# A change to a kernel

A Trainium2 kernel in raw Bass. Each change is traced through the code before it is run; then its result is given, and at the end why.

## The inputs

The reference program's inputs, by name, type and shape:

~~~text
x: float32 [625, 768]
src: int32 [10000]
dst: int32 [10000]
edge_type_4: int32 [10000]
L0_gnn_W1: float32 [4, 768, 768]
L0_gnn_root1: float32 [768, 768]
L0_gnn_b1: float32 [768]
L0_gnn_W2: float32 [4, 768, 768]
L0_gnn_root2: float32 [768, 768]
L0_gnn_b2: float32 [768]
L0_gnn_W3: float32 [4, 768, 768]
L0_gnn_root3: float32 [768, 768]
L0_gnn_b3: float32 [768]
L1_gnn_W1: float32 [768, 768]
L1_gnn_b1: float32 [768]
L1_gnn_W2: float32 [768, 768]
L1_gnn_b2: float32 [768]
L2_gnn_W1: float32 [768, 1024]
L2_gnn_a_src1: float32 [4, 256]
L2_gnn_a_dst1: float32 [4, 256]
L2_gnn_b1: float32 [1024]
L2_gnn_g1: float32 [1024]
L2_gnn_be1: float32 [1024]
L2_gnn_Wr1: float32 [768, 1024]
L2_gnn_br1: float32 [1024]
L2_gnn_W2: float32 [1024, 768]
L2_gnn_a_src2: float32 [1, 768]
L2_gnn_a_dst2: float32 [1, 768]
L2_gnn_b2: float32 [768]
L2_gnn_g2: float32 [768]
L2_gnn_be2: float32 [768]
L2_gnn_Wr2: float32 [1024, 768]
L2_gnn_br2: float32 [768]
L3_gnn_W1: float32 [768, 768]
L3_gnn_a_src1: float32 [8, 96]
L3_gnn_a_dst1: float32 [8, 96]
L3_gnn_b1: float32 [768]
L3_gnn_W2: float32 [768, 768]
L3_gnn_a_src2: float32 [1, 768]
L3_gnn_a_dst2: float32 [1, 768]
L3_gnn_b2: float32 [768]
~~~

## The kernel

This version passes the check below. Parts that the changes do not touch are left out, as marked.

~~~python
from contextlib import ExitStack
import concourse.bass as bass
from concourse import mybir
F32 = mybir.dt.float32
F32R = mybir.dt.float32r
BF16 = mybir.dt.bfloat16
FP16 = mybir.dt.float16
I32 = mybir.dt.int32
I16 = mybir.dt.int16
ALU = mybir.AluOpType
ACT = mybir.ActivationFunctionType
AX = mybir.AxisListType
N = 625
D = 768
E = 10000
BP = 125
NB = N // BP
KC = D // 128
# ... lines 19 to 33 left out
HEADS2, C2 = 4, 256
HEADS3, C3 = 8, 96
# ... lines 36 to 43 left out
PIECES = [(0, 384), (384, 384)]
# ... lines 45 to 65 left out
        self.index = g.index + 1 if g else 0
# ... lines 67 to 81 left out
        self.head0 = g.head0 + g.heads if g else 0
        self.tile0 = g.tile0 + len(g.tiles) if g else 0
        self.unit0 = g.unit0 + len(g.units) if g else 0
# ... lines 85 to 89 left out
        self.end = chunk + (2 if residual else 1) * n * k
# ... lines 91 to 126 left out
Q2 = Attention(Q1, HEADS3, C3, KC, PIECES, False, BASE_L3, False,
# ... lines 128 to 154 left out
        self.ident = at("ident", [128, 128], F32, 0)
# ... lines 156 to 172 left out
        self.xh = at("xT_hi", [128, KC, NX], F32R, x)
        self.xl = at("xT_lo", [128, KC, NX], F32R, x + 15072)
# ... lines 175 to 211 left out
        self.first = edge("block_first_tile", [128, NB], F32, 7648)
# ... lines 213 to 225 left out
        self.before = at("strictly_before", [128, BP], BF16, tail + 3072)
# ... lines 227 to 251 left out
        self.resid = at("residual_product", [128, NB, HID], F32, ah + 35936)
        self.tiles = at("score_tiles", [128, 12, N], F32, ah + 56416)
        self.more = at("more_tiles", [128, 6, N], F32, x + 30144)
        self.elu = at("elu_exp", [128, 2, NB, C3], F32, ah + 56416 + 8 * 4 * N)
# ... lines 256 to 258 left out
        self.par = [at("par0", [128, HID], F32, h), at("par1", [128, HID], F32, tail),
                    None, at("par3", [128, HID], F32, x + 40000)]
# ... lines 261 to 289 left out
def program(nc, x, src, dst, etype, weights, rgcn_bias, gcn_bias, vec, out):
    ctx = ExitStack()
    with ctx:
        nc.disable_value_cache = True
        mem = Memory(nc)
        ps = ctx.enter_context(nc.psum_tensor("psum", [128, 8 * 512], F32))
        def sem(name):
            return ctx.enter_context(nc.semaphore(name))
# ... lines 298 to 340 left out
        turned = sem("turned")
        xT_hi_ready = sem("xT_hi_ready")
        xT_lo_ready = sem("xT_lo_ready")
# ... lines 344 to 381 left out
        def unit(k, m, i):
            return [(c, m) for c in range(i * (k // 2), (i + 1) * (k // 2))]
        def unit_out(t, u):
            return t[:, u[0][0]:u[-1][0] + 1, nodes(u[0][1])]
        def unit_in(b, u):
            return ps[:, b * 512:b * 512 + len(u) * BP].rearrange("p (c n) -> p c n", c=len(u))
# ... lines 388 to 391 left out
        RING_BANKS, WIDE_BANKS = [5, 6, 7], [7, 0, 1, 2, 3, 4]
# ... lines 393 to 439 left out
        cols_kept = sem("cols_kept")
# ... lines 441 to 443 left out
        tile_scored = sem("tile_scored")
# ... lines 445 to 451 left out
        part_done = sem("part_done")
        z_ready = sem("z_ready")
        part_read = sem("part_read")
        feat_biased = sem("feat_biased")
        br1_loaded = sem("br1_loaded")
        rows_added = sem("rows_added")
        bias_added = sem("bias_added")
        mask_done = sem("mask_done")
        mask_read = sem("mask_read")
# ... lines 461 to 466 stand in the diff
            while a < off + N:
                e = min(off + N, (a // 512 + 1) * 512)
                yield a, e, a - off, e - off
                a = e
        def row_col(q):
# ... lines 472 to 481 left out
        def scored(q, h, k):
            return q.source0 + h * NB + k + 1
# ... lines 484 to 489 left out
        def steep_row(q, h):
            a = pair_col(q, h, 0)
            return ps[0:BP, a:a + N]
        def flat_row(h):
            return mem.tiles[0:BP, 6 + h % 2, :]
        def turned_part(q, v, first, last):
            return bank(q.turn_banks[v % len(q.turn_banks)], (first - 4 * v) * BP, (last - 4 * v) * BP)
        def blocks(t):
# ... lines 498 to 503 stand in the diff
            a, width = q.units[u]
            return bank(q.out_bank(u), 0, width)
# ... lines 506 to 511 stand in the diff
            return mem.br1[0][0:BP, a:a + width] if a < HW else mem.br1[1][0:BP, a - HW:a - HW + width]
        def feat(q, m, h0=0, h1=None):
            v = mem.feat[0:BP, 0:NB * q.heads * q.w].rearrange("p (m h w) -> p m h w", m=NB, h=q.heads)
            return v[:, m, h0:q.heads if h1 is None else h1, 0:q.c]
        def feat_flat(q, m, a, e):
# ... lines 517 to 529 left out
        def in_steps(*stages):
            for step in range(NB + max(lag for _, lag in stages)):
                for stage, lag in stages:
                    if 0 <= step - lag < NB:
                        stage(step - lag)
        @block.sync
        def _(sp):
# ... lines 537 to 572 left out
        def _(pool):
# ... lines 574 to 604 left out
            def place_tiles():
                first, size = mem.first, mem.size_f
# ... lines 607 to 620 left out
                nc.gpsimd.tensor_scalar(mem.word_i[0:1, :], mem.word_f[0:1, :], 128.0, None, ALU.mult).then_inc(place_ready, 1)
            place_tiles()
            def split(c, slot, raw_slot, turn):
                pool.wait_ge(w_used, c - WRING + 1)
                pool.wait_ge(raw_loaded[raw_slot], 16 * turn)
                pool.sem_inc(pool_turn, 1)
                nc.gpsimd.tensor_copy(mem.wh[:, slot, :], mem.raw[:, raw_slot, :]).then_inc(w_hi_ready, 1)
                pool.wait_ge(w_hi_ready, c + 1)
                nc.gpsimd.tensor_tensor(mem.wl[:, slot, :], mem.raw[:, raw_slot, :],
                                        mem.wh[:, slot, :].bitcast(F32), ALU.subtract).then_inc(w_lo_ready, 1)
# ... lines 631 to 634 left out
            def split_lo(c0, c1):
                for c in range(c0, c1):
                    pool.wait_ge(w_hi_ready, c + 1)
                    nc.gpsimd.tensor_tensor(mem.wl[:, c % WRING, :], mem.raw[:, c % RAW, :],
                                            mem.wh[:, c % WRING, :].bitcast(F32), ALU.subtract).then_inc(w_lo_ready, 1)
# ... lines 640 to 652 left out
            def q1_feature_bias(m):
                pool.wait_ge(gemm_read, Q1.gemm0 + NB * len(Q1.pieces))
                f = feat_flat(Q1, m, 0, D)
                nc.gpsimd.tensor_tensor(f, f, mem.par[1][0:BP, 0:D], ALU.add).then_inc(feat_biased, 1)
            def q0_gain(b):
                pool.wait_ge(normed[2], b + 1)
                nc.gpsimd.tensor_tensor(dest0(b), dest0(b), mem.par[1][0:BP, :], ALU.mult).then_inc(gained, 1)
# ... lines 660 to 688 left out
            def skip_row(m):
                x = mem.xres[0:BP, m, :]
                nc.gpsimd.tensor_tensor(x, x, mem.par[3][0:BP, 0:D], ALU.add).then_inc(rows_added, 1)
# ... lines 692 to 695 left out
            def q1_gain(b):
                pool.wait_ge(normed[3], b + 1)
                nc.gpsimd.tensor_tensor(mem.xres[0:BP, b, :], mem.xres[0:BP, b, :], mem.par[0][0:BP, 0:D], ALU.mult
# ... lines 699 to 701 left out
            nc.gpsimd.tensor_tensor(mem.par[3][0:BP, 0:D], mem.par[3][0:BP, 0:D], mem.par0b[0:BP, :], ALU.add
# ... lines 703 to 710 left out
            split_to(Q1.end)
            pool.wait_ge(rows_added, 1 + NB)
            for b in range(NB):
                q1_residual(b)
                if b:
                    q1_gain(b - 1)
            split_to(Q1.end + 4)
# ... lines 718 to 728 stand in the diff
                r = mem.xres[0:BP, m, :]
                nc.gpsimd.tensor_tensor(r, r, mem.par[1][0:BP, 0:D], ALU.add).then_inc(res_biased, 1)
        @block.scalar
        def _(act):
            def turn_hi(u0, k, dst_hi, func, m, banks=RING_BANKS):
                for i in range(2):
                    act.wait_ge(turned, u0 + (2 * m + i + 1))
                    u = unit(k, m, i)
                    nc.scalar.activation(unit_out(dst_hi, u), unit_in(turn_bank(2 * m + i, banks), u), func
                                         ).then_inc(xT_hi_ready, 1)
            def read_sweep(s):
                act.wait_ge(sweep_done, s + 1)
                act.wait_ge(decoded, s * PER_SWEEP)
                nc.scalar.activation(mem.packed[0:BP, 0:4, 512:NC],
                                     bank(5).rearrange("p (m n) -> p m n", m=4)[:, :, 0:TAIL], ACT.Copy
                                     ).then_inc(sweep_read, 1)
                nc.scalar.activation(mem.packed[0:BP, 4, 512:NC], bank(6, 0, TAIL), ACT.Copy).then_inc(sweep_read, 1)
                for m in range(NB):
                    nc.scalar.activation(mem.packed[0:BP, m, 0:512], bank(m), ACT.Copy).then_inc(sweep_read, 1)
            def read_odd(s, m):
# ... lines 749 to 760 left out
                nc.scalar.activation(o, t, ACT.Copy, bias=-SNAP).then_inc(odd_ready, 1)
# ... lines 762 to 802 left out
            def counts_cast(r, m):
                act.wait_ge(decoded, (2 + r // 2) * PER_SWEEP + m + 1)
                p = span(m)
                nc.scalar.activation(mem.adj[r][0:p, m, :], mem.cnt[0:p, r, m, :], ACT.Copy).then_inc(adj_ready, 1)
            for m in range(NB):
                counts_cast(0, m)
            for i in range(H_LAYER):
# ... lines 810 to 815 left out
                if i == NB - 1:
                    nc.scalar.activation(mem.ctot[0:BP, :, :], mem.cnt[0:BP, 0, :, 0:N], ACT.Copy).then_inc(ctot_begun, 1)
# ... lines 818 to 821 left out
            def load_chunk(c):
# ... lines 823 to 825 left out
                if k == 0:
# ... lines 827 to 830 left out
                    for side in range(2):
                        act.dma_start(mem.pre_rows[:, n % 2, side, 0:width],
                                      vec[A_ROWS[i][side]][a:a + width].rearrange("(a n) -> a n", a=1)
                                      .to_broadcast([128, width])).then_inc(pre_rows_loaded[n % 2], 16)
# ... lines 835 to 896 left out
            def keep_row(h):
                act.wait_ge(row_sent, h + 1)
                a = row_col(Q0)
                nc.scalar.activation(kept_row(h), ps[0:BP, a:a + N], ACT.Copy, scale=1.0 - SLOPE).then_inc(row_kept, 1)
            def keep_columns(q, h):
                act.wait_ge(cols_turned, q.head0 + h - HEADS2 + 1)
                if q.by_head and h >= 2:
                    act.wait_ge(pair_sent, q.head0 + h - HEADS2 - 1)
                a = row_col(q)
                nc.scalar.activation(kept_columns(h)[:, 0:4 * BP], ps[0:2, a:a + 4 * BP], ACT.Copy)
                nc.scalar.activation(kept_columns(h)[:, 4 * BP:N], ps[0:2, a + 512:a + 512 + BP], ACT.Copy).then_inc(cols_kept, 1)
            def keep_flat(q, h):
                if apart(q, h):
                    act.wait_ge(flat_sent, h)
                else:
                    act.wait_ge(pair_sent, q.head0 + h - HEADS2 + 1)
                a = pair_col(q, h, 1)
                nc.scalar.activation(flat_row(h), ps[0:BP, a:a + N], ACT.Copy).then_inc(flat_kept, 1)
            def source_exps(q, h):
                for k in range(NB):
                    t = source_tile(q, h, k)
                    act.wait_ge(tile_scored, scored(q, h, k))
# ... lines 919 to 930 left out
            def feature_product(q):
                n = len(q.pieces)
                for g, bank_ in enumerate(q.banks[0:NB * n]):
# ... lines 934 to 936 left out
                    if g == NB - 1:
                        act.wait_ge(al_summed, q.index + 1)
# ... lines 939 to 953 left out
                    if g == NB - 1:
                        act.wait_ge(al_turned, q.index + 1)
                        nc.scalar.activation(mem.al[0:BP, :, 0:2 * q.heads],
                                             bank(7, 0, NB * 16).rearrange("p (m h) -> p m h", m=NB)[:, :, 0:2 * q.heads],
                                             ACT.Copy).then_inc(al_ready, 1)
# ... lines 959 to 979 left out
            def out_scaled(q, u, dest):
                act.wait_ge(z_ready, (u if q.index == 0 else len(Q0.units) + u // 2) + 1)
                act.wait_ge(part_done, q.unit0 + u + 1)
# ... lines 983 to 988 left out
                nc.scalar.activation(dest, bank(q.out_bank(u), 0, width), ACT.Copy, scale=z).then_inc(part_read, 1)
            def turn_hi_unit(u0, k, dst_hi, n, banks):
                act.wait_ge(turned, u0 + n + 1)
                u = unit(k, n // 2, n % 2)
                nc.scalar.activation(unit_out(dst_hi, u), unit_in(turn_bank(n, banks), u), ACT.Copy).then_inc(xT_hi_ready, 1)
            par = mem.par
# ... lines 995 to 1007 left out
            act.wait_ge(max_done, HEADS2 * NB)
# ... lines 1009 to 1017 left out
            def q0_read(j):
                h, b = Q0.tiles[j]
                if h == 0 and b >= 2:
                    act.wait_ge(layer_ready, b - 1)
# ... lines 1022 to 1038 left out
            act.wait_ge(layer_ready, NB)
# ... lines 1040 to 1052 left out
            for s in range(NB + 2):
# ... lines 1054 to 1056 left out
                elif s == NB:
                    split_hi(Q1.end + AHEAD)
                if 0 <= s - 2 < NB:
                    turn_hi(T_Q[2], KC, mem.xh, ACT.Copy, s - 2)
# ... lines 1061 to 1063 left out
                if s < NB:
                    q1_read(s, 1)
                    std(3)(s)
                    norm(3, x_res, x_res)(s)
            load_row("L3_gnn_b1", par[1], D)
# ... lines 1069 to 1078 stand in the diff
                    ins = nc.scalar.activation(strip(h)[:, m, :], head_out(h)[:, m, 0:C3], ACT.Copy,
                                               scale=mem.z[0:BP, m, h % 2:h % 2 + 1])
                ins.then_inc(part_read, 1)
            for h in range(HEADS3):
# ... lines 1083 to 1088 stand in the diff
                    source_exps(Q2, h + 1)
# ... lines 1090 to 1099 stand in the diff
                if s < NB:
                    std(5)(s)
                if s:
                    norm(5, x_nat, x_res)(s - 1)
        @block.vector
        def _(dve):
            steps = [0]
            def link(ins):
                steps[0] += 1
                ins.then_inc(vchain, 1)
                dve.wait_ge(vchain, steps[0])
            def turn_lo(u0, k, dst_hi, dst_lo, relu, m, banks=RING_BANKS):
                for i in range(2):
                    dve.wait_ge(xT_hi_ready, u0 + (2 * m + i + 1))
                    u = unit(k, m, i)
                    o, i_, h = (unit_out(dst_lo, u), unit_in(turn_bank(2 * m + i, banks), u),
                                unit_out(dst_hi, u).bitcast(F32))
                    if relu:
                        ins = nc.vector.scalar_tensor_tensor(o, i_, 0.0, h, ALU.max, ALU.subtract)
                    else:
                        ins = nc.vector.tensor_tensor(o, i_, h, ALU.subtract)
                    ins.then_inc(xT_lo_ready, 1)
# ... lines 1122 to 1130 left out
            nc.vector.tensor_tensor(mem.inside[0:BP, 1:NB - 1, :], mem.beyond[0:BP, 0:NB - 2, :],
                                    mem.beyond[0:BP, 1:NB - 1, :], ALU.subtract).then_inc(blocks_known, 1)
# ... lines 1133 to 1143 left out
            nc.vector.tensor_copy(mem.col_sums[0:ET, :], ps[0:ET, 0:NB]).then_inc(columns_ready, 1)
# ... lines 1145 to 1196 left out
            def decode(s, m):
# ... lines 1198 to 1201 left out
                if q == 0:
                    nc.vector.scalar_tensor_tensor(e_all, o_all, -float(BASE), v, ALU.mult, ALU.add).then_inc(decoded, 1)
# ... lines 1204 to 1221 left out
            def h_lo(i, m, u, scale=None):
# ... lines 1223 to 1225 left out
                if scale is None:
                    nc.vector.tensor_tensor(o, p, h, ALU.subtract).then_inc(h_lo_ready, 1)
# ... lines 1228 to 1292 left out
            def over_rows(n, t, a, e):
                dve.wait_ge(over_done, n + 1)
                v = t[96:BX, NB - 1, a:e]
                nc.vector.scalar_tensor_tensor(v, v.bitcast(F32), mem.keep[96:BX, :], ps[96:BX, 7 * 512:7 * 512 + e - a],
                                               ALU.mult, ALU.add).then_inc(over_read, 1)
# ... lines 1298 to 1307 left out
            def shift(n):
                def stage(m):
# ... lines 1310 to 1312 left out
                    nc.vector.scalar_tensor_tensor(mem.shift[0:BP, m:m + 1], mem.mv[0:BP, m, 0:1], -1.0, t,
                                                   ALU.mult, ALU.mult).then_inc(shift_ready[n], 1)
                return stage
            def lo(t, k=KC, relu=False, banks=RING_BANKS):
                dst = (mem.xh, mem.xl) if k == KC else (mem.xh8, mem.xl8)
                return lambda m: turn_lo(t, k, *dst, relu, m, banks)
# ... lines 1319 to 1323 left out
            def relation_sum(l, f, r, m):
# ... lines 1325 to 1337 left out
                nc.vector.scalar_tensor_tensor(o, bank(m, 0, HW), mem.inv[0:BP, r, m:m + 1], plus,
                                               ALU.mult, ALU.add).then_inc(out_read, 1)
# ... lines 1340 to 1351 left out
            def counts_with_loops(m):
# ... lines 1353 to 1357 left out
                nc.vector.tensor_tensor(v, v, mem.ident[0:BP, 0:BP], ALU.add).then_inc(loops_added, 1)
            def gcn_lo(m):
                dve.wait_ge(gcn_hi_ready, m + 1)
                nc.vector.tensor_tensor(mem.cl[0:BP, m, :], mem.cf[0:BP, m, :], mem.ch[0:BP, m, :].bitcast(F32),
                                        ALU.subtract).then_inc(gcn_lo_ready, 1)
            pre_n = [0]
            def weight_sum(raw, row, out):
# ... lines 1365 to 1368 left out
                return nc.vector.tensor_tensor_reduce(
                    out=mem.pre_out[:, n % 2, 0:raw.shape[-1]], in0=raw, in1=row, scale=1.0, scalar=0.0,
                    op0=ALU.mult, op1=ALU.add, accum_out=out).then_inc(pre_sums, 1)
# ... lines 1372 to 1413 left out
            def beside(l, f, i):
# ... lines 1415 to 1433 left out
                if l == 0 and f == 1:
# ... lines 1435 to 1438 left out
                    if i == 7:
                        dve.wait_ge(over_done, 2 * NREL + 1)
                        v = mem.dinv[96:BX, NB - 1:NB]
                        nc.vector.scalar_tensor_tensor(v, v, mem.keep[96:BX, :], ps[96:BX, 7 * 512:7 * 512 + 1],
                                                       ALU.mult, ALU.add).then_inc(over_read, 1)
# ... lines 1444 to 1487 left out
            dve.wait_ge(xT_lo_ready, 2 * UNITS)
            extra_columns()
            for l in range(1, RLAYERS):
# ... lines 1491 to 1496 left out
                if l < RLAYERS - 1:
                    in_steps((lambda m: root_sum(l, 1, m), 0),
                             (lo(l * UNITS + UNITS, relu=True, banks=WIDE_BANKS), 1))
                    dve.wait_ge(xT_lo_ready, (l + 2) * UNITS)
# ... lines 1501 to 1507 left out
            dve.wait_ge(xT_lo_ready, T_L1)
# ... lines 1509 to 1528 left out
            def gcn_sums(layer, f, m, plus):
                n = OUT_L1 + (layer * 2 + f) * NB + m + 1
                dve.wait_ge(out_done, n)
                nc.vector.scalar_tensor_tensor(x_nat(m, f * HW, (f + 1) * HW), bank(m, 0, HW), mem.dinv[0:BP, m:m + 1],
                                               plus, ALU.mult, ALU.add).then_inc(out_read, 1)
                return n
            for layer in range(2):
                for f in range(2):
# ... lines 1537 to 1546 left out
                    elif layer == 0:
                        in_steps((lambda m: gcn_sums(0, 1, m, mem.bias1[0:BP, 0, HW:D]), 0),
                                 (lo(T_L1, relu=True), 2))
                        dve.wait_ge(xT_lo_ready, T_L1 + UNITS)
# ... lines 1551 to 1562 left out
            def scores_begin(q):
                v = mem.feat[0:BP, 0:NB * q.heads * q.w].rearrange("p (h w) -> p h w", w=q.w)
                link(nc.vector.memset(v[:, :, q.c:q.w], 1.0))
                dve.wait_ge(al_ready, q.index + 1)
# ... lines 1567 to 1573 left out
            def largest(q, h, m):
# ... lines 1575 to 1577 left out
                elif m == 0:
                    dve.wait_ge(row_sent, q.head0 + h + 1)
# ... lines 1580 to 1587 left out
            def columns(q, h):
                dve.wait_ge(max_done, (q.head0 + h + 1) * NB)
# ... lines 1590 to 1596 left out
            def probs(q, tiles):
                cnt = mem.cnt_loop if q.loops else mem.ctot
                end = [i for i, part in enumerate(q.parts) if part[0] < q.turns_within(tiles)][-1] + 1
                for v, j, c0, c1 in q.parts[parts_made[q.index]:end]:
# ... lines 1601 to 1603 left out
                    if i >= 0 and c0 == 0:
                        if not q.by_head:
                            dve.wait_ge(part_done, q.unit0 + i + 1)
                        elif i % NB == NB - 1:
                            dve.wait_ge(part_done, q.unit0 + i // NB + 1)
# ... lines 1609 to 1611 left out
                    nc.vector.scalar_tensor_tensor(blocks(p_tile(q, j))[:, c0:c1, :], t, 1.0, cnt[0:BP, c0:c1, nodes(b)],
                                                   ALU.min, ALU.mult).then_inc(prob_ready, 1)
                parts_made[q.index] = max(parts_made[q.index], end)
            def score(q, h, k):
                if k == 0:
                    dve.wait_ge(pair_sent, q.head0 + h - HEADS2 + 1)
                    dve.wait_ge(flat_kept, q.head0 + h - HEADS2 + 1)
                    if q.by_head and h >= 2:
                        dve.wait_ge(part_done, q.unit0 + h - 1)
                nc.vector.scalar_tensor_tensor(source_tile(q, h, k), steep_row(q, h), mem.al_steep[0:BP, k, h:h + 1], flat_row(h),
                                               ALU.add, ALU.max).then_inc(tile_scored, 1)
            def finish(q, h, k):
                cnt, t = mem.cnt_loop if q.loops else mem.ctot, source_tile(q, h, k)
                dve.wait_ge(tile_exp, scored(q, h, k))
                nc.vector.scalar_tensor_tensor(t, t, 1.0, cnt[0:BP, k, 0:N], ALU.min, ALU.mult).then_inc(tile_ready, 1)
# ... lines 1627 to 1630 left out
            def inverse(z, sums, guard):
                if guard:
                    link(nc.vector.tensor_scalar(z, sums, 1e-16, None, ALU.add))
                    sums = z
                return nc.vector.reciprocal(z, sums)
            def lo_unit(u0, k, dst_hi, dst_lo, n, banks):
                dve.wait_ge(xT_hi_ready, u0 + n + 1)
                u = unit(k, n // 2, n % 2)
                nc.vector.tensor_tensor(unit_out(dst_lo, u), unit_in(turn_bank(n, banks), u), unit_out(dst_hi, u).bitcast(F32),
                                        ALU.subtract).then_inc(xT_lo_ready, 1)
            def q0_stat(b, f):
                dve.wait_ge(part_read, 4 * b + 2 * f + 2)
                return stat(b, f, dest0(b)[:, f * 512:(f + 1) * 512])
            def q0_out(b):
# ... lines 1645 to 1649 left out
                nc.vector.scalar_tensor_tensor(r, t, 0.0, r, ALU.max, ALU.add).then_inc(layer_ready, 1)
# ... lines 1651 to 1664 left out
            for j in range(4 * NB + 7):
                if j + 3 < 4 * NB:
                    steep_or_flat(Q0, j + 3)
                if j < 4 * NB:
                    h, b = Q0.tiles[j]
                    dve.wait_ge(part_done, j + 1)
                    inverse(mem.z[0:BP, b, h:h + 1], bank(Q0.out_bank(j), C2, C2 + 1), False).then_inc(z_ready, 1)
# ... lines 1672 to 1687 left out
            def q1_stat(b, half):
                dve.wait_ge(part_read, Q1.unit0 + 2 * b + half + 1)
# ... lines 1690 to 1703 left out
            for s in range(NB + 2):
                if s < NB:
                    dve.wait_ge(part_done, Q1.unit0 + 2 * s + 1)
                    inverse(mem.z[0:BP, s, 0:1], bank(Q1.out_bank(2 * s), HW, HW + 1), False).then_inc(z_ready, 1)
                    q1_stat(s, 0)
                if 0 <= s - 2 < NB:
                    turn_lo(T_Q[2], KC, mem.xh, mem.xl, False, s - 2)
# ... lines 1711 to 1714 left out
                    link(q1_stat(s, 1))
                    var(3, s)
                    shift(3)(s)
            def head_z(h):
                dve.wait_ge(part_done, Q2.unit0 + h + 1)
# ... lines 1720 to 1730 stand in the diff
                score(Q2, 0, k)
            for h in range(HEADS3):
                if h + 1 < HEADS3:
                    scores_of(Q2, h + 1)
                for k in range(NB):
# ... lines 1736 to 1751 stand in the diff
                t = mem.xn[0:BP, b, a:a + HW]
                dve.wait_ge(res_biased, b + 1)
                link(nc.vector.scalar_tensor_tensor(t, bank(Q3.out_bank(2 * b + half), 0, HW), mem.z[0:BP, b, 0:1],
                                                    x_res(b, a, a + HW), ALU.mult, ALU.add))
                dve.sem_inc(part_read, 1)
# ... lines 1757 to 1762 left out
            for s in range(NB):
                dve.wait_ge(part_done, Q3.unit0 + 2 * s + 1)
                link(inverse(mem.z[0:BP, s, 0:1], bank(Q3.out_bank(2 * s), HW, HW + 1), True))
# ... lines 1766 to 1772 left out
        def _(pe):
            def of(t):
                return lambda m, c: t[0:BP, m, c * 128:(c + 1) * 128]
            def turn(k, column, u0, m, banks=RING_BANKS):
                for i in range(2):
                    q = 2 * m + i
                    used = [p for p in range(q) if turn_bank(p, banks) == turn_bank(q, banks)]
                    if used:
                        pe.wait_ge(xT_lo_ready, u0 + used[-1] + 1)
                    b = turn_bank(q, banks) * 512
                    for j, (c, _) in enumerate(unit(k, m, i)):
                        ins = nc.tensor.transpose(ps[:, b + j * BP:b + (j + 1) * BP], column(m, c),
                                                  mem.ident[0:BP, 0:BP])
                    ins.then_inc(turned, 1)
# ... lines 1787 to 1819 left out
            def agg1(layer, f, s, after_gemm):
                n = f * NB + s
                i = H_L1 + layer * 2 * NB + n
                if layer == 0 and n == 0:
                    pe.wait_ge(xT_lo_ready, T_L1)
# ... lines 1825 to 1853 left out
            def begin_sweep(s):
                pe.wait_ge(onehot_ready, s * GROUP + 1)
                pe.wait_ge(consts_ready, 4)
                if s == 0:
                    pe.wait_ge(xT_lo_ready, UNITS)
# ... lines 1859 to 1940 left out
            def product(l, f, i):
# ... lines 1942 to 1944 left out
                if l == 1 and f == 0 and i < 2:
                    pe.wait_ge(xT_lo_ready, UNITS + 2 * (i + 1))
# ... lines 1947 to 1951 left out
            def agg(l, f, i):
# ... lines 1953 to 1958 left out
                if l and f == 0 and i == 0:
                    pe.wait_ge(xT_lo_ready, (l + 1) * UNITS)
# ... lines 1961 to 1988 left out
            def turn_out(l):
                def stage(m):
                    pe.wait_ge(root_read, (l - 1) * 2 * NB + NB + m + 1)
                    turn(KC, of(mem.xn), l * UNITS + UNITS, m, WIDE_BANKS)
                    if m == NB - 2:
                        pe.wait_ge(xT_lo_ready, l * UNITS + UNITS + 2)
# ... lines 1995 to 2001 left out
            def gcn_product(layer, f, s):
# ... lines 2003 to 2005 left out
                elif layer:
                    pe.wait_ge(xT_lo_ready, T_L1 + UNITS)
                else:
                    pe.wait_ge(root_read, (RLAYERS - 1) * 2 * NB - 1 + n)
                if layer == 0 and f == 0:
                    pe.wait_ge(xT_lo_ready, T_L1 - UNITS + 2 * (s + 1))
# ... lines 2012 to 2034 left out
            def mask_row(n):
# ... lines 2036 to 2039 left out
                for s in range(a // BP, e // BP):
                    ins = nc.tensor.matmul(bank(7, s * BP - a, s * BP - a + BP), mem.ch[0:BP, s, nodes(m)].bitcast(F32),
                                           mem.ident[0:BP, 0:BP], start=True, stop=True)
                ins.then_inc(mask_done, 1)
            for layer in range(2):
                if layer:
                    for m in range(NB):
                        pe.wait_ge(out_read, OUT_L1 + NB + m + 1)
                        turn(KC, of(mem.xn), T_L1, m)
                for f in range(2):
                    for s in range(NB):
                        if layer or f or s >= 2:
                            gcn_product(layer, f, s)
                        for n in masks_at(layer, f * NB + s):
                            mask_row(n)
                        if s:
                            agg1(layer, f, s - 1, s == NB - 1)
# ... lines 2057 to 2063 stand in the diff
                        last = max(u for u in range(len(before.units)) if before.out_bank(u) == m)
                        pe.wait_ge(part_read, before.unit0 + last + 1)
                    else:
                        pe.wait_ge(gemm_read, before.gemm0 + len(before.banks))
                gemm_block(bank(q.banks[m], 0, q.pieces[0][1]), xh, xl, m, q.k, q.chunk, q.chunk,
                           q.pieces[0][1], True).then_inc(gemm_done, 1)
            def chunk_step(q, xh, xl, piece, j):
# ... lines 2071 to 2075 left out
                for m in range(NB):
# ... lines 2077 to 2079 left out
                    if j == 0 and piece == 1 and q.banks[g] == 7 and not q.residual:
                        pe.wait_ge(al_ready, q.index + 1)
                    o, h, l = bank(q.banks[g], 0, width), xh[:, j, nodes(m)], xl[:, j, nodes(m)]
# ... lines 2083 to 2094 left out
            def residual_unit(q, xh, xl, i):
# ... lines 2096 to 2099 left out
                gemm_block(bank(q.banks[g], 0, width), xh, xl, m, q.k, c, c, width, True, owed=owed[0]).then_inc(gemm_done, 1)
                owed[0] = m == NB - 1
            def early_scores(q, xh, xl, u0):
                pe.wait_ge(xT_lo_ready, u0 + 2 * NB)
                pe.wait_ge(wa_ready, q.index + 1)
# ... lines 2105 to 2114 left out
            def turn_scores(q):
                pe.wait_ge(al_copied, 2 * (q.index + 1))
# ... lines 2117 to 2121 left out
            def send_row(q, h):
                if h == 0:
                    pe.wait_ge(al_ready, q.index + 1)
# ... lines 2125 to 2128 left out
                else:
                    pe.wait_ge(cols_kept, q.head0 + h - HEADS2)
                    if q.pair_bank(h - 1) == q.row_bank:
                        pe.wait_ge(tile_scored, scored(q, h - 1, NB - 1))
# ... lines 2133 to 2137 left out
            def turn_columns(q, h):
                pe.wait_ge(cols_ready, q.head0 + h + 1)
# ... lines 2140 to 2143 left out
            def send_columns(q, h):
                pe.wait_ge(cols_kept, q.head0 + h - HEADS2 + 1)
                if h:
                    pe.wait_ge(tile_scored, scored(q, h - 1, NB - 1))
# ... lines 2148 to 2169 left out
            def sum_unit(q, j, u):
                h, b = q.tiles[j]
                a, width = q.units[u]
                if u >= q.out_banks:
                    pe.wait_ge(part_read, q.unit0 + u - q.out_banks + 1)
                for k in range(NB):
                    p = blocks(p_tile(q, j))[:, k, :] if q.index == 0 else source_tile(q, h, k)[:, nodes(b)]
# ... lines 2177 to 2182 left out
            def sum_tile(q, j, between=None):
                if q.index == 0:
                    pe.wait_ge(prob_ready, q.parts_of_tile(j))
                else:
                    pe.wait_ge(tile_ready, scored(q, 0, NB - 1))
                if j == 0:
                    pe.wait_ge(gemm_read, q.gemm0 + NB * len(q.pieces))
                    if q.loops:
                        pe.wait_ge(feat_biased, NB * (q.index + 1))
                if q.heads == 1:
                    sum_unit(q, j, 2 * j).then_inc(part_done, 1)
                    if between is not None:
                        between()
# ... lines 2196 to 2207 stand in the diff
                                               feat_flat(Q2, k, h * Q2.w, h * Q2.w + Q2.w), start=(k == 0 and b == 0),
                                               stop=(k == NB - 1), skip_group_check=True)
# ... lines 2210 to 2216 stand in the diff
                        send_row(q, h)
                    if step in q.columns_at:
                        what, h = q.columns_at[step]
                        turn_columns(q, h) if what == "turn" else send_columns(q, h)
                    chunk_step(q, xh, xl, 1 + step // q.k, step % q.k)
            def turn_unit(column, u0, n, k, banks):
                used = [p for p in range(n) if turn_bank(p, banks) == turn_bank(n, banks)]
                if used:
                    pe.wait_ge(xT_lo_ready, u0 + used[-1] + 1)
                b = turn_bank(n, banks) * 512
                for j, (c, _) in enumerate(unit(k, n // 2, n % 2)):
                    ins = nc.tensor.transpose(ps[:, b + j * BP:b + (j + 1) * BP], column(n // 2, c), mem.ident[0:BP, 0:BP])
                ins.then_inc(turned, 1)
            def q0_begin(m):
                if m == NB - 1:
                    early_scores(Q0, mem.xh, mem.xl, T_Q[0])
                first_piece(Q0, mem.xh, mem.xl, T_Q[0], m)
            in_steps((turn_normed(1, T_Q[0]), 0), (q0_begin, 2))
            turn_scores(Q0)
            chunks_and_scores(Q0, mem.xh, mem.xl)
            def turn_x8(n):
                pe.wait_ge(layer_ready, n // 2 + 1)
# ... lines 2239 to 2263 left out
            early_scores(Q1, mem.xh8, mem.xl8, T_Q[1])
# ... lines 2265 to 2267 left out
            def turn_x2(m):
                if m == 0:
                    pe.wait_ge(tile_scored, scored(Q1, 0, NB - 1))
                turn_normed(4, T_Q[2])(m)
            def q2_first(m):
                first_piece(Q2, mem.xh, mem.xl, T_Q[2], m)
# ... lines 2274 to 2281 left out
            turn_x2(4)
            q2_first(2)
            q2_first(3)
            early_scores(Q2, mem.xh, mem.xl, T_Q[2])
            q2_first(4)
# ... lines 2287 to 2306 stand in the diff
                sum_tile(Q3, j)
def lay_chunks(mats):
    import numpy as np
    out = []
    for w, pieces in mats:
        for a, width in pieces:
# ... lines 2313 to 2361 left out
~~~

## The check

Each version is built for the chip and then run in the instruction-level simulator with its race detector on. The run must end, and the outputs must be finite and agree with the reference within bounds. A version can fail by a data race, a semaphore race, a deadlock, NaN or inf, wrong values, a read of memory that it has not written, or a refusal by the build. The simulator fills memory that was never written with NaN and refuses most reads of bytes that still belong to an earlier tile.

## Change 1, to the kernel above

~~~diff
--- before.py
+++ after.py
@@ -461,6 +461,10 @@
         layer_ready = sem("layer_ready")
         elu_in = sem("elu_in")
         elu_out = sem("elu_out")
+        elu_pos = sem("elu_pos")
+        elu_low = sem("elu_low")
+        last_biased = sem("last_biased")
+        last_ready = sem("last_ready")
         T_Q = [T_L1 + (1 + i) * UNITS for i in range(4)]
         def score_pieces(off):
             a = off
@@ -498,6 +502,8 @@
             return t.rearrange("p (c n) -> p c n", c=NB)
         def head_out(h):
             return ps[0:BP, h % 2 * 512:h % 2 * 512 + NB * Q2.w].rearrange("p (m w) -> p m w", m=NB)
+        def bias_strip(h):
+            return mem.par[1][0:BP, h * C3:(h + 1) * C3].rearrange("p (a c) -> p a c", a=1).to_broadcast([BP, NB, C3])
         def strip(h):
             return mem.resid[0:BP, :, h * C3:(h + 1) * C3]
         def unit_bank(q, u):
@@ -506,6 +512,9 @@
         def dest0(b):
             return mem.dest0[b % 2][0:BP, :]
         X8_BANKS = [4] * 6 + [5, 6, 7, 4]
+        X3_UNITS = [(m, i) for i in range(2) for m in range(NB)]
+        X3_BANKS = [2, 3, 4, 5, 6, 7, 5, 6, 7, 5]
+        LAST = HEADS3 - 1
         Q0_BESIDE = {0: (4,), 1: (5,), 2: (6,), 3: (7,), 4: (8,), 5: (9,), 6: (10,), 7: (11,), 8: (12,), 10: (13,), 12: (14,)}
         X8_AT = {13: 0, 14: 1, 15: 2, 16: 3, 17: 4, 18: 5, 20: 6, 21: 7, 24: 8, 25: 9}
         def br1_row(a, width):
@@ -718,11 +727,15 @@
             q1_gain(NB - 1)
             split_to(Q2.end + 8)
             pool.wait_ge(params_loaded, 16 * 9)
-            for h in range(HEADS3):
-                t = strip(h)
-                b = mem.par[1][0:BP, h * C3:(h + 1) * C3].rearrange("p (a c) -> p a c", a=1).to_broadcast([BP, NB, C3])
+            for h in range(LAST):
+                e, t = mem.elu[0:BP, h % 2, :, :], strip(h)
                 pool.wait_ge(part_read, Q2.unit0 + h + 1)
-                nc.gpsimd.tensor_tensor(t, t, b, ALU.add).then_inc(elu_in, 1)
+                nc.gpsimd.tensor_tensor(t, t, bias_strip(h), ALU.add).then_inc(elu_in, 1)
+                pool.wait_ge(elu_out, h + 1)
+                nc.gpsimd.tensor_scalar(e, e, 1.0, -1.0, ALU.min, ALU.add).then_inc(elu_low, 1)
+                pool.wait_ge(elu_low, h + 1)
+                pool.wait_ge(elu_pos, h + 1)
+                nc.gpsimd.tensor_tensor(t, t, e, ALU.add).then_inc(layer_ready, 1)
             split_to(NCHUNKS)
             pool.wait_ge(params_loaded, 16 * 10)
             for m in range(NB):
@@ -1069,10 +1082,20 @@
             split_hi(Q1.end + AHEAD)
             feature_product(Q2)
             def elu_exp(h):
-                act.wait_ge(elu_in, h + 1)
+                if h < LAST:
+                    act.wait_ge(elu_in, h + 1)
+                else:
+                    act.wait_ge(last_biased, 1)
                 if h >= 2:
                     act.wait_ge(layer_ready, NB + h - 1)
                 nc.scalar.activation(mem.elu[0:BP, h % 2, :, :], strip(h), ACT.Exp).then_inc(elu_out, 1)
+                if h < LAST:
+                    nc.scalar.activation(strip(h), strip(h), ACT.Relu).then_inc(elu_pos, 1)
+            def turn_hi_x3(n):
+                m, i = X3_UNITS[n]
+                u = unit(KC, m, i)
+                act.wait_ge(turned, T_Q[3] + n + 1)
+                nc.scalar.activation(unit_out(mem.xh, u), unit_in(X3_BANKS[n], u), ACT.Copy).then_inc(xT_hi_ready, 1)
             def head_read(h):
                 act.wait_ge(z_ready, len(Q0.units) + NB + h + 1)
                 for m in range(NB):
@@ -1083,6 +1106,9 @@
                 if h + 1 < HEADS3:
                     keep_columns(Q2, h + 1)
                     keep_flat(Q2, h + 1)
+                else:
+                    for n in range(NB):
+                        turn_hi_x3(n)
                 if h:
                     head_read(h - 1)
                 if h + 1 < HEADS3:
@@ -1090,10 +1116,9 @@
                 if h:
                     elu_exp(h - 1)
                 split_hi(min(chunks_split[0] + 3, Q2.end + AHEAD))
-            head_read(HEADS3 - 1)
-            elu_exp(HEADS3 - 1)
-            for m in range(NB):
-                turn_hi(T_Q[3], KC, mem.xh, ACT.Copy, m)
+            elu_exp(LAST)
+            for n in range(NB, 2 * NB):
+                turn_hi_x3(n)
             load_row("L3_gnn_b2", par[1], D)
             feature_product(Q3)
             for s in range(NB + 1):
@@ -1720,11 +1745,21 @@
                 if h >= 2:
                     dve.wait_ge(part_read, Q2.unit0 + h - 1)
                 inverse(mem.z[0:BP, :, h % 2], head_out(h)[:, :, C3], True).then_inc(z_ready, 1)
-            def head_elu(h):
-                dve.wait_ge(elu_out, h + 1)
-                e, t = mem.elu[0:BP, h % 2, :, :], strip(h)
+            def last_head():
+                e, t, z = mem.elu[0:BP, LAST % 2, :, :], strip(LAST), mem.z[0:BP, :, LAST % 2:LAST % 2 + 1]
+                dve.wait_ge(part_done, Q2.unit0 + HEADS3)
+                link(inverse(mem.z[0:BP, :, LAST % 2], head_out(LAST)[:, :, C3], True))
+                link(nc.vector.tensor_tensor(t, head_out(LAST)[:, :, 0:C3], z.to_broadcast([BP, NB, C3]), ALU.mult))
+                nc.vector.tensor_tensor(t, t, bias_strip(LAST), ALU.add).then_inc(last_biased, 1)
+                dve.wait_ge(elu_out, HEADS3)
                 link(nc.vector.tensor_scalar(e, e, 1.0, -1.0, ALU.min, ALU.add))
-                nc.vector.scalar_tensor_tensor(t, t, 0.0, e, ALU.max, ALU.add).then_inc(layer_ready, 1)
+                nc.vector.scalar_tensor_tensor(t, t, 0.0, e, ALU.max, ALU.add).then_inc(last_ready, 1)
+            def turn_lo_x3(n):
+                m, i = X3_UNITS[n]
+                u = unit(KC, m, i)
+                dve.wait_ge(xT_hi_ready, T_Q[3] + n + 1)
+                nc.vector.tensor_tensor(unit_out(mem.xl, u), unit_in(X3_BANKS[n], u), unit_out(mem.xh, u).bitcast(F32),
+                                        ALU.subtract).then_inc(xT_lo_ready, 1)
             scores_begin(Q2)
             scores_of(Q2, 0)
             for k in range(NB):
@@ -1736,16 +1771,15 @@
                     finish(Q2, h, k)
                 if h:
                     head_z(h - 1)
-                if h >= 2:
-                    head_elu(h - 2)
                 if h + 1 < HEADS3:
                     for k in range(NB):
                         score(Q2, h + 1, k)
-            head_z(HEADS3 - 1)
-            head_elu(HEADS3 - 2)
-            head_elu(HEADS3 - 1)
-            for m in range(NB):
-                lo(T_Q[3])(m)
+            for n in range(NB):
+                turn_lo_x3(n)
+            last_head()
+            for n in range(NB, 2 * NB):
+                turn_lo_x3(n)
+            dve.sem_inc(part_read, 1)
             def last_half(b, half):
                 dve.wait_ge(part_done, Q3.unit0 + 2 * b + half + 1)
                 a = 0 if half else HW
@@ -2057,7 +2091,7 @@
                     agg1(layer, f, NB - 1, False)
             owed = [False]
             def first_piece(q, xh, xl, u0, m):
-                pe.wait_ge(xT_lo_ready, u0 + 2 * (m + 1))
+                pe.wait_ge(xT_lo_ready, u0 + (NB + m + 1 if q.index == 3 else 2 * (m + 1)))
                 if q.index in (1, 2):
                     before = LAYERS[q.index - 1]
                     if m < before.out_banks:
@@ -2196,12 +2230,12 @@
                     sum_unit(q, j, 2 * j + 1).then_inc(part_done, 1)
                 else:
                     sum_unit(q, j, j).then_inc(part_done, 1)
-            def sum_head(h):
-                if h == 0:
+            def sum_head(h, first, end):
+                if h == 0 and first == 0:
                     pe.wait_ge(gemm_read, Q2.gemm0 + NB * len(Q2.pieces))
-                elif h >= 2:
+                elif h >= 2 and first == 0:
                     pe.wait_ge(part_read, Q2.unit0 + h - 1)
-                for k in range(NB):
+                for k in range(first, end):
                     pe.wait_ge(tile_ready, scored(Q2, h, k))
                     for b in range(NB):
                         ins = nc.tensor.matmul(bank(Q2.out_bank(h), b * Q2.w, b * Q2.w + Q2.w), source_tile(Q2, h, k)[:, nodes(b)],
@@ -2210,7 +2244,25 @@
                         if owed[0]:
                             ins.then_inc(w_used, 1)
                             owed[0] = False
-                ins.then_inc(part_done, 1)
+                if end == NB:
+                    ins.then_inc(part_done, 1)
+            def turn_x3(n):
+                m, i = X3_UNITS[n]
+                if i:
+                    pe.wait_ge(layer_ready, NB + LAST)
+                    pe.wait_ge(last_ready, 1)
+                else:
+                    pe.wait_ge(layer_ready, NB + 4)
+                    pe.wait_ge(cols_kept, Q2.head0 + HEADS3 - HEADS2)
+                    if n >= 2:
+                        pe.wait_ge(tile_scored, scored(Q2, LAST, NB - 1))
+                used = [p for p in range(n) if X3_BANKS[p] == X3_BANKS[n]]
+                if used:
+                    pe.wait_ge(xT_lo_ready, T_Q[3] + used[-1] + 1)
+                b = X3_BANKS[n] * 512
+                for j, (c, _) in enumerate(unit(KC, m, i)):
+                    ins = nc.tensor.transpose(ps[:, b + j * BP:b + (j + 1) * BP], of(mem.resid)(m, c), mem.ident[0:BP, 0:BP])
+                ins.then_inc(turned, 1)
             def chunks_and_scores(q, xh, xl):
                 for step in range((len(q.pieces) - 1) * q.k):
                     for h in q.rows_at.get(step, ()):
@@ -2287,20 +2339,24 @@
             turn_scores(Q2)
             chunks_and_scores(Q2, mem.xh, mem.xl)
             for h in range(HEADS3):
-                if h + 1 < HEADS3:
+                if h < LAST:
                     turn_columns(Q2, h + 1)
+                if h:
+                    sum_head(h - 1, NB - 1, NB)
+                if h < LAST:
                     send_columns(Q2, h + 1)
                 if h + 2 < HEADS3:
                     send_row(Q2, h + 2)
-                sum_head(h)
-            def turn_q2(m):
-                pe.wait_ge(layer_ready, NB + HEADS3)
-                turn(KC, of(mem.resid), T_Q[3], m)
+                if h == LAST:
+                    for n in range(NB):
+                        turn_x3(n)
+                sum_head(h, 0, NB - 1)
+            sum_head(LAST, NB - 1, NB)
             def q3_begin(m):
                 if m == NB - 1:
                     early_scores(Q3, mem.xh, mem.xl, T_Q[3])
                 first_piece(Q3, mem.xh, mem.xl, T_Q[3], m)
-            in_steps((turn_q2, 0), (q3_begin, 2))
+            in_steps((lambda m: turn_x3(NB + m), 0), (q3_begin, 2))
             turn_scores(Q3)
             chunks_and_scores(Q3, mem.xh, mem.xl)
             for j in range(NB):
~~~

### Trace

**1. Hunks in order.**
- Four semaphores are added: elu_pos, elu_low, last_biased, last_ready.
- `bias_strip` is a par[1] broadcast. X3_UNITS, X3_BANKS and LAST=7 are new.
- Pool: for heads 0..6 it now does bias, min/add and the final add, and it increments `layer_ready`.
- ACT: `elu_exp` gains an in-place Relu. `turn_hi_x3` runs for n=0..4 inside the trip h=7 and for n=5..9 after. `head_read(7)` is removed.
- DVE: `head_elu` and `head_z(7)` are removed. `last_head`, `turn_lo_x3` and a bare `sem_inc(part_read)` are added.
- PE: the Q3 `first_piece` threshold changes. `sum_head` is split at k=4, and `turn_x3` replaces `turn_q2`.

**2. ELU arithmetic.** Pool forms t+bias, and ACT writes e=exp(t), then t=relu(t). Pool makes e=min(e,1)-1 and t=t+e, which is ELU. For head 7 there is no Relu, and DVE uses `scalar_tensor_tensor(t, t, 0.0, e, ALU.max, ALU.add)`, the same value. The operands are all fp32 SBUF, and Pool touches no PSUM.

**3. Does Relu overtake Exp's read of strip(h), or does Pool see stale data?** Exp reads the strip and Relu writes it on the same engine. The Trainium skill's PSUM page calls the ScalarE queue strict FIFO, and Relu reads nothing that Exp writes; whether that orders Relu's overwrite after Exp's read for the race detector is not shown. Pool touches e only after `elu_out, h+1`. It reads e again after its own `elu_low, h+1` and t after `elu_pos, h+1`. For h=0 each is 1, for h=3 each is 4, and for h=6 each is 7. Both the elu_low and elu_pos waits are present.

**4. Reuse of the elu slots.** The Exp for h=2 waits `layer_ready` NB+1, so head 0 is finished. The Exp for h=6 waits NB+5 (heads 0..4, slot 0 last used by 4). The Exp for h=7 waits NB+6 (heads 0..5, slot 1 last used by 5). Each value covers the previous tenant.

**5. Is the PE split of sum_head sound in PSUM?** Head 0 has k=0..3 at trip 0 and k=4 at trip 1. `start=(k == 0 and b == 0)` clears bank 0 only once. Between the two calls PE writes columns, pair and row for later heads. `head_out` puts the sums in banks h%2, and k=4 of head h-1 precedes k=0 of head h, which sits in the other bank. At trip 7, `turn_x3(0..4)` writes banks 2..6, also outside 0/1. The wait `part_read, Q2.unit0 + h - 1` remains at first==0; head 2 waits for head 0's read. `if end == NB` gives one part_done per head. The `owed` increment lands on the first matmul of `sum_head(0,0,4)`, which carries no part_done increment. Accumulation keeps its flags.

**6. Does the split close a cycle?** Trip h on DVE is `scores_of(h+1)`, finish(h), head_z(h-1), score(h+1).
- PE trip 1: turn_columns(2) needs cols_ready(2), made by scores_of before head_z(0). Then sum_head(0,4,5) needs tile_ready(0,4), made in trip 0. head_z(0) is thereby released. send_columns(2) needs cols_kept(2) and tile_scored(1,4), the latter from DVE trip 0.
- score(2) waits part_done of head 0, already issued ahead of send_columns(2).
- Trip 4: sum_head(3,4,5) precedes send_columns(5), and score(5) waits part_done of heads 0..3. This is met.
- Trip 7: sum_head(6,4,5) comes first, so head_z(6) passes. finish(7) needs exps from ACT trip 6. PE transposes 0..4 need `layer_ready` NB+4, cols_kept(7) and tile_scored(7,4), all made from work issued by trip 6. ACT and DVE read them, then last_head waits head 7, whose tiles finish(7) had already made.
No circular edge appears.

**7. Pool's added waits: can ACT's split_hi starve?** Pool now waits elu_out(7), issued in ACT trip 7 before that trip's split_hi. In the old order Pool stayed in its loop until head_read(7), after every split_hi in the ACT loop. Nothing in that loop therefore relied on Pool's `split_to(NCHUNKS)`. After the loop, ACT's elu_exp(7) needs only last_biased and Pool heads 0..5.

**8. turn_x3 data.** unit(6,m,0) is c=0..2, columns 0..383, exactly heads 0..3 (4×96), and the wait is NB+4. i=1 takes columns 384..767, heads 4..7, under NB+7 and `last_ready, 1`. Strip 7 starts at column 672, so DVE's writes are disjoint from phase one.

**9. turn_x3 banks.** n=0..4 use 2,3,4,5,6 and n=5 uses 7. n=6 uses bank 5 and waits T+4, n=7 uses 6 with T+5, n=8 uses 7 with T+6, n=9 uses 5 with T+7. DVE's read follows ACT's through xT_hi_ready. What of the score rows still in banks 2..7? n≥2 waits `tile_scored(Q2, LAST, NB-1)`, which itself follows flat_kept. n=0,1 wait only cols_kept(7); send_columns(7) had already waited tile_scored for head 6. Whether head 7's pair avoids banks 2 and 3 depends on pair_col, which is left out. The row region being separate from the pair fits the `n >= 2` condition, but this stays unproved.

**10. xh/xl written while head 7 is still being summed.** Sums read source tiles and feat. xh ends before x+15072, xl before x+30144, and `more_tiles` begins at x+30144, so those do not overlap. The Q2 products that read xh precede the `turned` increments on PE, where the Trainium skill's TensorE page says matmuls complete in program order. Other aliases are not printed.

**11. last_head.** part_done Q2.unit0+8 covers bank 1. z slot 1 was last read by ACT head_read(5), in trip 6, before turn_hi_x3(0..4), whose xT_hi increments DVE has waited for. The inverse and the multiply are linked. The multiply takes one PSUM input and a `[BP,NB,1]` broadcast from SBUF. The bias add's result is re-read after elu_out 8, which ACT issues only after last_biased, so that same-engine RAW is ordered. par[1] holds the right row through Pool's params_loaded, elu_in, ACT, xT_hi. The b2 load into par[1] follows ACT's waits for elu_in 7 and last_biased.

**12. Does the bare part_read increment race?** ACT raises it to unit0+7; DVE's extra comes after xT_hi_ready T+10, which ACT emits after head_read(6). Pool's largest wait is unit0+7, so no earlier waiter can be met wrongly. The total is Q3.unit0 as before. The increment guards no data: bank 1's read was linked. z_ready loses one, but Q3's printed code calls inverse under link with no z_ready wait. layer_ready's Pool increments follow the Q0 ones on DVE causally.

**13. Q3 start.** first_piece(m) waits T+NB+m+1: 6 for m=0, 10 for m=4. Unit (m,0) is n=m, (m,1) is n=5+m, both covered. In in_steps, q3_begin(0) comes after turn_x3(7), and T+6 is reachable since turns 0..5 are issued. turn_x3(8) needs T+6 and 9 needs T+7, both already turned. T+6 also follows last_head and ACT head_read(6), so banks 0 and 1 are free, and DVE's reads of banks 2..4 precede it. early_scores waits T+10.

**14. Weighing.** No fault was found in the printed lines. The riskiest new access is the early transpose into banks 2 and 3, closed by `pe.wait_ge(cols_kept, Q2.head0 + HEADS3 - HEADS2)` provided the unseen pair layout lies above them. If it does not, a PSUM race would be the first failure. The forecast is a pass.

Verdict before the run: it passes the check (chance of passing: 84 in 100).

### Result

The version passed the check. It also gave the right result on a Trainium2 chip.

## Why change 1 passed

A near version failed with a semaphore race:

~~~text
SemaphoreRace: DVE (I-6354) increments semaphore 235:elu_in from 7 to 8 and is not ordered after Activation (I-2822)'s wait for it >= 7, which can be met by Pool (I-1036) (incremented it to 7) and also by this update: on hardware the wait may pass after either.
~~~

From that version to this one:

~~~diff
--- before.py
+++ after.py
@@ -464,4 +464,5 @@
         elu_pos = sem("elu_pos")
         elu_low = sem("elu_low")
+        last_biased = sem("last_biased")
         last_ready = sem("last_ready")
         T_Q = [T_L1 + (1 + i) * UNITS for i in range(4)]
@@ -1082,5 +1083,8 @@
             feature_product(Q2)
             def elu_exp(h):
-                act.wait_ge(elu_in, h + 1)
+                if h < LAST:
+                    act.wait_ge(elu_in, h + 1)
+                else:
+                    act.wait_ge(last_biased, 1)
                 if h >= 2:
                     act.wait_ge(layer_ready, NB + h - 1)
@@ -1747,5 +1751,5 @@
                 link(inverse(mem.z[0:BP, :, LAST % 2], head_out(LAST)[:, :, C3], True))
                 link(nc.vector.tensor_tensor(t, head_out(LAST)[:, :, 0:C3], z.to_broadcast([BP, NB, C3]), ALU.mult))
-                nc.vector.tensor_tensor(t, t, bias_strip(LAST), ALU.add).then_inc(elu_in, 1)
+                nc.vector.tensor_tensor(t, t, bias_strip(LAST), ALU.add).then_inc(last_biased, 1)
                 dve.wait_ge(elu_out, HEADS3)
                 link(nc.vector.tensor_scalar(e, e, 1.0, -1.0, ALU.min, ALU.add))
~~~

The easiest place to break was the bias hand-off of head 7, which moves from Pool to DVE while ACT may not yet have passed its wait for head 6.

In trip h=7 ACT issues `turn_hi_x3(n)` for five units, then `head_read(6)`, then `elu_exp(6)` with its wait for `elu_in` >= 7. DVE enters `last_head` once `xT_hi_ready` reaches T_Q[3]+5 and `part_done` covers head 7. Neither condition follows ACT's wait for 7 or Pool's seventh increment.

In the near version that last bias add incremented `elu_in`. The message names exactly this: DVE's update from 7 to 8 "is not ordered after" ACT's wait for >= 7, which Pool's increment or this one can meet. Had DVE come before Pool's seventh, ACT could have run Exp on strip 6 before its bias was added.

The passing version gives DVE `.then_inc(last_biased, 1)` and ACT `act.wait_ge(last_biased, 1)`. `elu_in` then has Pool alone as its incrementer, in the printed lines, and ends at 7. `last_ready` likewise keeps DVE's final result off `layer_ready`, which Pool is still raising.

The deciding rule, that a wait must not be open to different unordered increments, comes from the message.

The trace in hindsight. The forecast was right, but the central risk was only partly examined. Step 11 used `last_biased` for the read-after-write of strip 7. No step asked why head 7 could not share `elu_in`, or why `last_ready` stands apart from `layer_ready`. Step 12 did ask that kind of question, for `part_read`, and closed it correctly with ACT's `head_read(6)` before T+10.

Step 9 is false in "n=0,1 wait only cols_kept(7)": they also wait `layer_ready` for NB + 4, as step 8 says. Step 5 is false in "Between the two calls PE writes columns, pair and row for later heads": between `sum_head(h, 0, NB - 1)` and `sum_head(h, NB - 1, NB)` PE issues at most `turn_columns(Q2, h + 2)`, since `send_columns` and `send_row` come after the second call.

Steps 9, 10 and 13 rested on left-out bank and alias lines. The pass settles, for this build, that the transposes into banks 2 and 3 do not race with head 7's score rows.

To carry over. When the last trip of a loop moves from one engine to another, check for each semaphore it incremented whether the new engine's increment is ordered, for every earlier wait on that count, after the wait or after the increments that the wait counts; if it is after neither, a separate semaphore or an added ordering is needed.
